# A change to a kernel

A Trainium2 kernel in raw Bass. Each change is traced through the code before it is run; then its result is given, and at the end why.

## The inputs

The reference program's inputs, by name, type and shape:

~~~text
L0_attn_x: float32 [16, 256, 128]
L0_attn_W_qkv: float32 [128, 384]
L0_attn_ln_gamma: float32 [8]
L0_attn_ln_beta: float32 [8]
L0_attn_W_proj: float32 [128, 128]
L0_attn_b_proj: float32 [128]
L0_ffn_Wqkv: float32 [6, 128, 3072]
L0_ffn_q_scale: float32 [6, 64]
L0_ffn_k_scale: float32 [6, 64]
L0_ffn_Wo: float32 [6, 1024, 128]
L0_ffn_ln_g: float32 [6, 128]
L0_ffn_ln_b: float32 [6, 128]
L0_ffn_W1: float32 [6, 128, 682]
L0_ffn_b1: float32 [6, 682]
L0_ffn_W2: float32 [6, 341, 128]
L0_ffn_b2: float32 [6, 128]
~~~

## The kernel

This version passes the check below. Parts that the changes do not touch are left out, as marked.

~~~python
import numpy as np
import concourse.bass as bass
from concourse import mybir
from contextlib import ExitStack
F32 = mybir.dt.float32
F32R = mybir.dt.float32r
I32 = mybir.dt.int32
ALU = mybir.AluOpType
ACT = mybir.ActivationFunctionType
AX = mybir.AxisListType
P = 128
SEQS, LEN, DM = 16, 256, 128
TOKENS = SEQS * LEN
BLOCKS = LEN // P
TILES = TOKENS // P
W1N, H1, DH1 = 64, 16, 8
DEPTH, HEADS, DH, WIN = 6, 16, 64, 32
INNER = HEADS * DH
PAIRS = HEADS // 2
UNIT = 512
KEYS = 2 * WIN
RING = 4
NBLOCKS = SEQS * BLOCKS
NORMS = 2 * HEADS + BLOCKS
QK_SCALE = 8.0
LN_EPS = 1e-5
HID = int(DM * 4 * 2 / 3)
# ... lines 28 to 32 left out
LN_IN_SCALE = 65536.0
HALF_LOG = 5.545177444479562
def consts():
    half = np.arange(0, DH, 2, dtype=np.float32)
# ... lines 37 to 42 left out
    scale = (base[None, :].astype(np.float32) ** power[:, None]).astype(np.float32)
    scale = np.concatenate([scale, scale], -1)
    sign = np.concatenate([-np.ones(DH // 2), np.ones(DH // 2)]).astype(np.float32)
    cos, sin = np.cos(freqs), np.sin(freqs)
    rot = np.stack([QK_SCALE * cos * scale, QK_SCALE * sin * scale * sign,
                    cos / scale, sin / scale * sign]).astype(np.float32)
    rot = rot.reshape(4, BLOCKS, P, DH).transpose(2, 0, 1, 3).copy()
    i, j = np.arange(P)[:, None], np.arange(KEYS)[None, :]
    seen = (i % WIN <= j) & (j <= i % WIN + WIN)
# ... lines 52 to 60 stand in the diff
    with ctx:
        def sb(name, shape, dt=F32):
            return ctx.enter_context(nc.sbuf_tensor(name, shape, dt))
        def sem(name):
            return ctx.enter_context(nc.semaphore(name))
        X1 = sb("X1", [P, TILES, DM])
# ... lines 67 to 77 stand in the diff
        wo_sb = sb("wo_sb", [P, PAIRS, DM])
        w1_raw = sb("w1_raw", [P, 2 * HID])
# ... lines 80 to 89 left out
        sq = sb("sq", [P, 2, INNER])
        ts = sb("ts", [P, 2, INNER])
        qk = sb("qk", [P, 2, 2, INNER])
# ... lines 93 to 96 left out
        qT = sb("qT", [P, PAIRS, 4, 2 * WIN])
        kT = sb("kT", [P, PAIRS, WIN + LEN])
        VA = sb("VA", [P, RING, INNER])
        VB = sb("VB", [P, RING, INNER])
        Sx = sb("Sx", [P, 2, PAIRS, 2, KEYS])
        mx = sb("mx", [P, 2, HEADS])
        den = sb("den", [P, 2, HEADS])
        rden = sb("rden", [P, 2, HEADS])
        PT = sb("PT", [P, PAIRS, P])
        oT = sb("oT", [P, PAIRS, P])
# ... lines 107 to 116 left out
        PA0, PA1, PB, PC = (ctx.enter_context(nc.psum_tensor(f"pair{i}", [P, 1024], F32)) for i in range(4))
        banks = [x[:, k * 512:(k + 1) * 512] for x in (PA0, PA1, PB, PC) for k in range(2)]
        STEP = {
            "q_done": 1, "k_done": 1, "v_done": 1, "squared": 2, "rotated": 2, "summed": 2, "guarded": 1, "ln_done": 1,
            "seeded": 1, "newton": 3, "normed": 1, "added": 2, "scaled": 2, "qkT_done": 2, "qkT_kept": 2, "s_done": 1,
# ... lines 122 to 124 left out
        PER_SEQ = {
            "xs_hi": 2, "xs_ready": 2, "turned": 1, "measured": 1, "averaged": 1, "centred": 1, "varied": 1, "xn_done": 1,
            "turned_back": 1, "x_kept": 1, "low_done": 1, "w1_done": 3, "gelu_done": 3, "gated": 3, "w2_done": 1, "x_done": 1,
# ... lines 128 to 140 stand in the diff
        ENGINES = 4
        PHASE_AHEAD = ENGINES + 1
        def meet(e, number):
            e.drain().then_inc(S["phase"], 1)
# ... lines 145 to 163 stand in the diff
        def rep(ap, n, inner):
            return ap.rearrange("p (o d) -> p o d", o=1).broadcast_to([P, n, inner])
        def h3(ap, d):
            return ap.rearrange("p (n d) -> p n d", d=d)
        V_ = nc.vector
        T_ = nc.tensor
        A_ = nc.scalar
        G_ = nc.gpsimd
        def mm(out, lhsT, rhs, start=True, stop=True, **k):
# ... lines 173 to 391 stand in the diff
            def at(self, t):
                self.t = t
                return self
            def times(self, n):
                if isinstance(self.turn, int):
                    return self.turn * n
                if n not in self.known:
                    self.known[n] = self.e.snap(self.turn * n)
# ... lines 400 to 424 left out
        def steps(e, step):
# ... lines 426 to 435 left out
        def project(pair, high, low, first):
# ... lines 437 to 449 left out
        def step_pe(e, pl):
# ... lines 451 to 454 left out
            if pl.has(0):
# ... lines 456 to 469 left out
                project(one, high, low, 0).then_inc(S["q_done"], 1)
# ... lines 471 to 494 left out
            if pl.has(3):
# ... lines 496 to 501 left out
                for a in range(PAIRS):
                    for w, values in enumerate((VB, VA)):
                        for pair in range(2):
                            for odd in range(2):
                                rows = slice(pair * KEYS, (pair + 1) * KEYS)
                                head = 2 * a + odd
                                to = pair * UNIT + a * KEYS + w * WIN
# ... lines 509 to 525 left out
            if q is not None:
# ... lines 527 to 533 left out
                for c, (lo, size) in enumerate(HTILE):
# ... lines 535 to 540 left out
                    for k in (1, 0):
                        at = slice(k * HID + lo, k * HID + lo + size)
                        to = bank[0:size, (1 - k) * LEN:(2 - k) * LEN]
# ... lines 544 to 579 left out
            if pl.has(1):
# ... lines 581 to 588 left out
                for a in range(PAIRS):
                    for pair in range(2):
                        for w in range(2):
                            key0 = bb * P + (2 * pair + w) * WIN
                            to = a * P + pair * KEYS
# ... lines 594 to 839 left out
        def step_pool(e, pl):
# ... lines 841 to 879 left out
            if pl.norms(0):
                e.wait_ge(S["seeded"], blocks(pl, "seeded", 0, 1))
                G_.tensor_tensor(rnt[:, :], ss[:, :], rn0[:, :], ALU.mult).then_inc(S["newton"], 1)
                e.wait_ge(S["newton"], blocks(pl, "newton", 0, 1))
                G_.tensor_tensor(rnt[:, :], rnt[:, :], rn0[:, :], ALU.mult).then_inc(S["newton"], 1)
                e.wait_ge(S["newton"], blocks(pl, "newton", 0, 2))
                apart(e)
                G_.tensor_scalar(rnt[:, :], rnt[:, :], -0.5, 1.5, ALU.mult, ALU.add).then_inc(S["newton"], 1)
# ... lines 888 to 892 left out
                G_.tensor_tensor(rn[:, now, :], rnt[:, :], rn0[:, :], ALU.mult).then_inc(S["normed"], 1)
        def step_sp(sp, pl):
            t, r, b = pl.t, pl.t % RING, pl.t % BLOCKS
            turn = pl.turn
            if not pl.last and t == DRAIN:
# ... lines 898 to 905 left out
                sp.dma_start(w1_raw[:, :], fw1[turn + 1, :, :]).then_inc(S["fw1_loaded"], 16)
# ... lines 907 to 924 left out
            if q is not None:
# ... lines 926 to 931 left out
                sp.dma_start(xf[0:64, q % 2, :], xT[0:64, at:at + LEN]).then_inc(S[f"xf{q % 2}"], 16)
                sp.dma_start(xf[64:P, q % 2, 1:LEN], xT[64:P, at:at + LEN - 1]).then_inc(S[f"xf{q % 2}"], 16)
            if pl.has(0):
                shift_values(sp, pl)
        def shift_values(sp, pl):
# ... lines 937 to 943 left out
            sp.dma_start(VB[WIN:P, r, :], VA[0:P - WIN, r, :]).then_inc(done, 16)
            if b == 1:
                sp.dma_start(VB[0:WIN, r, :], VA[P - WIN:P, r - 1, :]).then_inc(done, 16)
# ... lines 947 to 950 left out
        def finish(e, who):
            with e.Fori(0, GROUPS) as i:
                if who == "act":
                    e.wait_ge(S["o_t"], i + 1)
                    A_.activation(o_in, xT[:, bass.ds(i * GROUP, GROUP)], ACT.Copy).then_inc(S["o_copied"], 1)
                if who == "pe":
                    e.wait_ge(S["o_copied"], i + 1)
                    e.wait_ge(S["o_sum"], i + 1)
                    for t in range(NT):
                        last = tr(FT1[0][:, t * P:(t + 1) * P], o_in[:, t * P:(t + 1) * P])
                    last.then_inc(S["o_t"], 1)
                if who == "dve":
                    e.wait_ge(S["o_t"], i + 2)
                    V_.tensor_tensor(X1[:, bass.ds(i * NT, NT), :], X1[:, bass.ds(i * NT, NT), :],
                                     h3(FT1[0][:, :], P), ALU.add).then_inc(S["o_sum"], 1)
        def clear(dve):
            V_.memset(kT[:, :, 0:WIN], 0.0)
            V_.memset(qT[:, :, :, :], 0.0)
            for r in range(0, RING, BLOCKS):
                V_.memset(VB[0:WIN, r, :], 0.0)
            for x in (xs_h, xs_l):
                V_.memset(x[64:P, :, 0:1].bitcast(F32), 0.0)
            V_.memset(xf[64:P, :, 0:1], 0.0)
# ... lines 974 to 983 stand in the diff
            sp.dma_start(w2_sb[:, :, :].rearrange("p a b -> p (a b)"), fw2[0, :, :]).then_inc(S["w2_loaded"], 16)
# ... lines 985 to 988 left out
            sp.dma_start(w1_raw[:, :], fw1[0, :, :]).then_inc(S["fw1_loaded"], 16)
            steps(sp, step_sp)
            o = out.rearrange("(t p) d -> p t d", p=P)
            for i in range(GROUPS):
                sp.wait_ge(S["o_sum"], i + 2)
                sp.dma_start(o[:, i * NT:(i + 1) * NT, :], X1[:, i * NT:(i + 1) * NT, :]).then_inc(S["stored"], 16)
            sp.wait_ge(S["stored"], 16 * GROUPS)
# ... lines 996 to 1009 stand in the diff
            steps(pool, step_pool)
# ... lines 1011 to 1022 stand in the diff
                round_x(act, first, q)
            steps(act, step_act)
            meet(act, 2)
# ... lines 1026 to 1033 stand in the diff
            meet(dve, 2)
# ... lines 1035 to 1042 stand in the diff
            meet(pe, 2)
            finish(pe, "pe")
def kernel(L0_attn_x, L0_attn_W_qkv, L0_attn_ln_gamma, L0_attn_ln_beta, L0_attn_W_proj, L0_attn_b_proj, L0_ffn_Wqkv,
           L0_ffn_q_scale, L0_ffn_k_scale, L0_ffn_Wo, L0_ffn_ln_g, L0_ffn_ln_b, L0_ffn_W1, L0_ffn_b1, L0_ffn_W2,
           L0_ffn_b2):
    import concourse.bacc as bacc
# ... lines 1049 to 1056 stand in the diff
    vectors = np.zeros((DEPTH, P, 10), np.float32)
    vectors[:, :, 0], vectors[:, :, 1], vectors[:, :, 8] = a(L0_ffn_ln_g), a(L0_ffn_ln_b), a(L0_ffn_b2)
    for k in range(2):
        for j, (lo, size) in enumerate(HTILE):
            vectors[:, :size, 2 + 3 * k + j] = a(L0_ffn_b1)[:, k * HID + lo:k * HID + lo + size]
    c_rot, c_small = consts()
    w = a(L0_ffn_Wqkv)
    arrays = {
        "x_in": a(L0_attn_x).reshape(TOKENS, DM),
# ... lines 1066 to 1082 left out
~~~

## The check

Each version is built for the chip and then run in the instruction-level simulator with its race detector on. The run must end, and the outputs must be finite and agree with the reference within bounds. A version can fail by a data race, a semaphore race, a deadlock, NaN or inf, wrong values, a read of memory that it has not written, or a refusal by the build. The simulator fills memory that was never written with NaN and refuses most reads of bytes that still belong to an earlier tile. The race detector takes semaphore waits and drains, with what follows from them, as order. Queue order serves between TensorE's matmuls and transposes, except in the row-tile case below; on another engine it does not order a compute instruction's write after an earlier compute instruction's read, whatever the distance. It also counts as data races, when nothing orders them, two engines on one PSUM bank and 32-partition quadrant, reads included; two matmuls from different row tiles of one tiling mode into one bank and quadrant; and two Pool instructions in which different Q7 cores both read or both write the same 16 partitions, the cores being counted from each operand's start partition. A wait on an engine's compute instruction covers its earlier compute instructions. Most reads of SBUF or PSUM bytes last written under another tensor's name are refused, padding included.

## Change 1, to the kernel above

~~~diff
--- before.py
+++ after.py
@@ -52,9 +52,8 @@
     first = seen & ((i >= 2 * WIN) | (j >= WIN))
     mask = np.where(np.concatenate([first, seen, seen, seen], 1), 0.0, -NEG)
     ident = np.eye(P)
-    head_mask = (np.arange(P)[:, None] // DH1 == np.arange(H1)[None, :])
-    parity = (np.arange(P)[:, None] // W1N == (np.arange(P)[None, :] // DH1) % 2)
-    small = np.concatenate([mask, ident, head_mask, parity], 1).astype(np.float32)
+    own_head = (np.arange(P)[:, None] % W1N // DH1 == np.arange(H1 // 2)[None, :])
+    small = np.concatenate([mask, ident, own_head], 1).astype(np.float32)
     return rot.reshape(P, -1), small
 def build(nc, x_in, w_first, wqkv, wo, qkscale, fw1, fw2, vectors, c_rot, c_small, out):
     ctx = ExitStack()
@@ -67,11 +66,10 @@
         xT = sb("xT", [P, TOKENS])
         rot = sb("rot", [P, 4, BLOCKS, DH])
         MW = BLOCKS * 2 * KEYS
-        small = sb("small", [P, MW + P + H1 + P])
+        small = sb("small", [P, MW + P + H1 // 2])
         mask = small[:, 0:MW]
         ident = small[:, MW:MW + P]
-        head_mask = small[:, MW + P:MW + P + H1]
-        parity = small[:, MW + P + H1:]
+        own_head = small[:, MW + P:]
         wq_raw = sb("wq_raw", [P, 3 * INNER])
         wq_h = sb("wq_h", [P, 3 * INNER], F32R)
         wq_l = sb("wq_l", [P, 3 * INNER], F32R)
@@ -128,13 +126,21 @@
         }
         LOADS = ("wq_loaded", "qks_loaded", "wo_loaded", "fw1_loaded", "w2_loaded", "g_loaded", "b1_loaded", "b2_loaded")
         PARTS = ("wq_high", "wq_low_q", "wq_low_k", "wq_low_v", "tabled", "w1_high", "w1_ready")
-        S = {n: sem(n) for n in (*STEP, *PER_SEQ, *LOADS, *PARTS, "xf0", "xf1", "vb0", "vb1", "vb2", "vb3", "phase", "loaded",
-                                 "stored", "lane0", "lane1", "lane2", "lane3", "opened", "o_copied", "o_t", "o_sum", "zeroed",
+        ONCE = ("w_loaded", "c_loaded", "rot_loaded", "x_in0", "x_in1", "x_in2", "x_in3", "w_summed", "w_meant", "w_centred", "v_zeroed", "v_cleared")
+        FIRST = {
+            "a_stats": 1, "a_aggr": 1, "a_xn": 1, "a_xT_done": 1, "a_xT_kept": 1, "a_qkv_done": 1, "a_squared": 1, "a_v_kept": 2,
+            "a_summed": 1, "a_eps": 2, "a_ln": 1, "a_seed": 1, "a_newton": 3, "a_normed": 1, "a_biased": 1, "a_qkn": 1,
+            "a_qkT_done": 1, "a_q_kept": 1, "a_k_kept": 1, "a_spread": 1, "a_scored": 1, "a_maxed": 1, "a_shifted": 1,
+            "a_exp": 1, "a_pT_done": 1, "a_pT_kept": 1, "a_pv_done": 1, "a_inverse": 1, "a_divided": 1, "a_oT_done": 1,
+            "a_oT_kept": 1, "a_y_done": 1, "a_resid": 1, "a_stats2": 1, "a_aggr2": 1, "a_z": 1, "a_zT_done": 1, "a_zT_kept": 1,
+        }
+        S = {n: sem(n) for n in (*STEP, *PER_SEQ, *LOADS, *PARTS, *ONCE, *FIRST, "xf0", "xf1", "vb0", "vb1", "vb2", "vb3", "phase",
+                                 "stored", "opened", "o_copied", "o_t", "o_sum", "zeroed",
                                  "cleared", "waited")}
         def apart(e):
             e.sem_inc(S["waited"], 1)
         def give_ahead(e):
-            for n in ("lane0", "lane1", "lane2", "lane3", "o_t", "o_sum"):
+            for n in ("o_t", "o_sum"):
                 e.sem_inc(S[n], 1)
             e.sem_inc(S["phase"], PHASE_AHEAD)
             e.sem_inc(S["x_done"], SEQS)
@@ -145,19 +151,12 @@
             e.wait_ge(S["phase"], number * ENGINES + PHASE_AHEAD)
             apart(e)
         block = ctx.enter_context(nc.Block())
-        LANES = 4
         w_qkv = w1_raw[:, 0:3 * P]
         w_proj = w1_raw[:, 3 * P:4 * P]
         bias_out = w1_raw[:, 4 * P:5 * P]
-        gamma_beta = w1_raw[:, 5 * P:5 * P + 2 * DH1]
-        WIDE = H1 * W1N
+        gamma, beta = w1_raw[:, 5 * P:5 * P + 1], w1_raw[:, 5 * P + 1:5 * P + 2]
         flat = lambda x: (x.rearrange("p a b c -> p (a b c)") if len(x.shape) == 4
                           else x.rearrange("p a b -> p (a b)"))
-        lane_large = [(x[:, 0:2 * WIDE], x[:, 2 * WIDE:3 * WIDE], x[:, 3 * WIDE:4 * WIDE])
-                      for x in (flat(VA[:, :, :]), flat(VB[:, :, :]), flat(qk[:, :, :, :]))]
-        lane_large.append((flat(kT[:, :, :])[:, 0:2 * WIDE], flat(PT[:, :, :]), flat(oT[:, :, :])))
-        lane_small = [x[:, k, :] for x in (sq, ts) for k in range(2)]
-        lane_stats = flat(qT[:, :, :, :])
         vec_half = sb("vec_half", [P, 1])
         def bc(ap, n, inner):
             return ap.rearrange("p (n o) -> p n o", o=1).broadcast_to([P, n, inner])
@@ -173,219 +172,322 @@
             return T_.matmul(out, lhsT, rhs, start=start, stop=stop, **k)
         def tr(out, in_, idn=None):
             return T_.transpose(out, in_, ident if idn is None else idn)
-        STAGE1_STEPS = (
-            "statistics", "aggregate", "epsilon", "log", "seed", "newton1", "newton2", "newton3", "normalise",
-            "transpose", "keep", "keep_twice", "project", "values", "sums", "means", "centre", "squares",
-            "square_sums", "head_epsilon", "head_log", "head_seed", "head_newton1", "head_newton2", "head_newton3",
-            "head_normalise", "gamma", "beta", "transpose_qk", "keep_q", "spread_k0", "spread_k1", "scores",
-            "maximum0", "maximum1", "subtract0", "subtract1", "exp", "row_sums", "inverse_sums",
-            "transpose_p0", "keep_p0", "transpose_p1", "keep_p1", "weigh_values", "divide", "transpose_o", "keep_o",
-            "project_out", "add_bias", "residual", "statistics_2", "aggregate_2", "epsilon_2", "log_2", "seed_2",
-            "newton1_2", "newton2_2", "newton3_2", "normalise_2", "transpose_2", "keep_2")
-        N1 = len(STAGE1_STEPS)
-        class Lane:
-            def __init__(self, lane):
-                large, small_ = lane_large[lane], lane_small[lane]
-                self.number, self.done = lane, S[f"lane{lane}"]
-                self.a, self.b = self.pair = banks[2 * lane:2 * lane + 2]
-                self.kx = large[0].rearrange("p (w k) -> p w k", w=2)
-                self.s, self.p = large[1:]
-                self.pt = self.s
-                self.xn, self.xnT = self.p[:, 0:P], self.p[:, P:2 * P]
-                self.qk, self.qk2, self.sq = (self.p[:, 2 * P * k:2 * P * (k + 1)] for k in (1, 2, 3))
-                self.v = small_[:, 0:2 * P]
-                self.twice = small_[:, 2 * P:4 * P]
-                self.o, self.oT, self.z, self.qT = (small_[:, k * P:(k + 1) * P] for k in (4, 5, 6, 7))
-                st = lane_stats[:, lane * 144:(lane + 1) * 144]
-                self.st6, self.mv, self.mu, self.variance = st[:, 0:6], st[:, 6:8], st[:, 6:7], st[:, 7:8]
-                self.inverse, self.scratch = st[:, 8:9], st[:, 9:10]
-                self.head_mean, self.head_var, self.head_inv = (st[:, 16 + 32 * k:48 + 32 * k] for k in range(3))
-                self.rsum, self.rden = st[:, 112:128], st[:, 128:144]
-        lanes = [Lane(lane) for lane in range(LANES)]
-        NH = 2 * H1
-        HALVES = [slice(0, H1 // 2), slice(H1 // 2, H1)]
-        def stage1(e, engine):
-            with e.Fori(0, TILES // LANES) as i:
-                def before(step):
-                    return i * N1 + (STAGE1_STEPS.index(step) + 1)
-                engine(e, before, [e.snap(i * LANES + lane) for lane in range(LANES)])
-        def root_act(e, before, v, scratch, y, log, seed):
-            for L in lanes:
-                e.wait_ge(L.done, before(log))
-                A_.activation(scratch(L), v(L), ACT.Ln, scale=LN_IN_SCALE).then_inc(L.done, 1)
-            for L in lanes:
-                e.wait_ge(L.done, before(seed))
-                A_.activation(y(L), scratch(L), ACT.Exp, scale=-0.5, bias=vec_half[:, 0:1]).then_inc(L.done, 1)
-        def root_dve(e, before, v, scratch, y, steps):
-            for L in lanes:
-                e.wait_ge(L.done, before(steps[0]))
-                V_.scalar_tensor_tensor(scratch(L), v(L), -0.5, y(L), ALU.mult, ALU.mult).then_inc(L.done, 1)
-            for L in lanes:
-                e.wait_ge(L.done, before(steps[1]))
-                V_.tensor_tensor(scratch(L), scratch(L), y(L), ALU.mult).then_inc(L.done, 1)
-            for L in lanes:
-                e.wait_ge(L.done, before(steps[2]))
-                V_.scalar_tensor_tensor(y(L), scratch(L), 1.5, y(L), ALU.add, ALU.mult).then_inc(L.done, 1)
-        def layernorm_dve(e, before, tile, dst, suffix):
-            for L in lanes:
-                e.wait_ge(L.done, before("statistics" + suffix))
-                apart(e)
-                V_.bn_stats(L.st6, X1[:, tile[L.number], :]).then_inc(L.done, 1)
-            for L in lanes:
-                e.wait_ge(L.done, before("aggregate" + suffix))
-                apart(e)
-                V_.bn_aggr(L.mv, L.st6).then_inc(L.done, 1)
-            for L in lanes:
-                e.wait_ge(L.done, before("epsilon" + suffix))
-                V_.tensor_scalar(L.variance, L.variance, LN_EPS, None, ALU.add).then_inc(L.done, 1)
-            root_dve(e, before, lambda L: L.variance, lambda L: L.scratch, lambda L: L.inverse,
-                     ["newton%d%s" % (k, suffix) for k in (1, 2, 3)])
-            for L in lanes:
-                e.wait_ge(L.done, before("normalise" + suffix))
-                V_.tensor_scalar(dst(L), X1[:, tile[L.number], :], L.mu, L.inverse,
-                                 ALU.subtract, ALU.mult).then_inc(L.done, 1)
-        def stage1_dve(e, before, tile):
-            layernorm_dve(e, before, tile, lambda L: L.xn, "")
-            for L in lanes:
-                e.wait_ge(L.done, before("values"))
-                V_.tensor_tensor(h3(L.v, P), h3(L.b[:, 0:2 * P], P), rep(parity, 2, P), ALU.mult).then_inc(L.done, 1)
-            for L in lanes:
-                e.wait_ge(L.done, before("sums"))
-                V_.tensor_reduce(L.head_mean, h3(L.a[:, 0:2 * P], DH1), axis=AX.X, op=ALU.add).then_inc(L.done, 1)
-            for L in lanes:
-                e.wait_ge(L.done, before("means"))
-                V_.tensor_scalar(L.head_mean, L.head_mean, 1.0 / DH1, None, ALU.mult).then_inc(L.done, 1)
-            for L in lanes:
-                e.wait_ge(L.done, before("centre"))
-                V_.tensor_tensor(h3(L.qk, DH1), h3(L.a[:, 0:2 * P], DH1), bc(L.head_mean, NH, DH1),
-                                 ALU.subtract).then_inc(L.done, 1)
-            for L in lanes:
-                e.wait_ge(L.done, before("square_sums"))
-                V_.tensor_reduce(L.head_var, h3(L.sq, DH1), axis=AX.X, op=ALU.add).then_inc(L.done, 1)
-            for L in lanes:
-                e.wait_ge(L.done, before("head_epsilon"))
-                V_.tensor_scalar(L.head_var, L.head_var, 1.0 / DH1, LN_EPS, ALU.mult, ALU.add).then_inc(L.done, 1)
-            root_dve(e, before, lambda L: L.head_var, lambda L: L.head_mean, lambda L: L.head_inv,
-                     ["head_newton%d" % k for k in (1, 2, 3)])
-            for L in lanes:
-                e.wait_ge(L.done, before("head_normalise"))
-                V_.tensor_tensor(h3(L.qk2, DH1), h3(L.qk, DH1), bc(L.head_inv, NH, DH1), ALU.mult).then_inc(L.done, 1)
-            for L in lanes:
-                e.wait_ge(L.done, before("gamma"))
-                V_.tensor_tensor(h3(L.qk, DH1), h3(L.qk2, DH1), rep(gamma_beta[:, 0:DH1], NH, DH1),
-                                 ALU.mult).then_inc(L.done, 1)
-            for L in lanes:
-                e.wait_ge(L.done, before("beta"))
-                V_.tensor_tensor(h3(L.qk2, DH1), h3(L.qk, DH1), rep(gamma_beta[:, DH1:2 * DH1], NH, DH1),
-                                 ALU.add).then_inc(L.done, 1)
-            for w in range(2):
-                for L in lanes:
-                    e.wait_ge(L.done, before("spread_k%d" % w))
-                    V_.tensor_tensor(h3(L.kx[:, w, :], W1N), rep(L.a[:, w * W1N:(w + 1) * W1N], H1, W1N),
-                                     bc(head_mask, H1, W1N), ALU.mult).then_inc(L.done, 1)
-            for half, heads in enumerate(HALVES):
-                for L in lanes:
-                    e.wait_ge(L.done, before("maximum%d" % half))
-                    V_.tensor_reduce(L.rsum[:, heads], h3(L.pair[half][:, :], W1N), axis=AX.X,
-                                     op=ALU.max).then_inc(L.done, 1)
-            for half, heads in enumerate(HALVES):
-                for L in lanes:
-                    e.wait_ge(L.done, before("subtract%d" % half))
-                    V_.tensor_tensor(h3(L.s[:, half * UNIT:(half + 1) * UNIT], W1N), h3(L.pair[half][:, :], W1N),
-                                     bc(L.rsum[:, heads], H1 // 2, W1N), ALU.subtract).then_inc(L.done, 1)
-            for L in lanes:
-                e.wait_ge(L.done, before("row_sums"))
-                V_.tensor_reduce(L.rsum, h3(L.p, W1N), axis=AX.X, op=ALU.add).then_inc(L.done, 1)
-            for L in lanes:
-                e.wait_ge(L.done, before("inverse_sums"))
-                V_.reciprocal(L.rden, L.rsum).then_inc(L.done, 1)
-            for L in lanes:
-                e.wait_ge(L.done, before("divide"))
-                V_.tensor_tensor(h3(L.o, DH1), h3(L.a[:, 0:P], DH1), bc(L.rden, H1, DH1), ALU.mult).then_inc(L.done, 1)
-            for L in lanes:
-                e.wait_ge(L.done, before("residual"))
-                V_.tensor_tensor(X1[:, tile[L.number], :], L.a[:, 0:P], L.xn, ALU.add).then_inc(L.done, 1)
-            layernorm_dve(e, before, tile, lambda L: L.z, "_2")
-        def stage1_pool(e, before, tile):
-            for L in lanes:
-                e.wait_ge(L.done, before("add_bias"))
-                G_.tensor_tensor(L.xn, X1[:, tile[L.number], :], bias_out, ALU.add).then_inc(L.done, 1)
-        def stage1_act(e, before, tile):
-            root_act(e, before, lambda L: L.variance, lambda L: L.scratch, lambda L: L.inverse, "log", "seed")
-            for L in lanes:
-                e.wait_ge(L.done, before("keep"))
-                A_.activation(L.xnT, L.b[:, 0:P], ACT.Copy).then_inc(L.done, 1)
-            for L in lanes:
-                e.wait_ge(L.done, before("keep_twice"))
-                A_.activation(L.twice.rearrange("p (w r t) -> p w r t", w=2, r=2),
-                              L.b[:, 0:P].rearrange("p (w o t) -> p w o t", w=2, o=1)
-                              .broadcast_to([P, 2, 2, W1N]), ACT.Copy).then_inc(L.done, 1)
-            for L in lanes:
-                e.wait_ge(L.done, before("squares"))
-                A_.activation(L.sq, L.qk, ACT.Square).then_inc(L.done, 1)
-            root_act(e, before, lambda L: L.head_var, lambda L: L.head_mean, lambda L: L.head_inv, "head_log", "head_seed")
-            for L in lanes:
-                e.wait_ge(L.done, before("keep_q"))
-                A_.activation(L.qT, L.b[:, 0:P], ACT.Copy).then_inc(L.done, 1)
-            for L in lanes:
-                e.wait_ge(L.done, before("exp"))
-                A_.activation(L.p, L.s, ACT.Exp).then_inc(L.done, 1)
-            for half in range(2):
-                for L in lanes:
-                    e.wait_ge(L.done, before("keep_p%d" % half))
-                    A_.activation(L.pt[:, half * UNIT:(half + 1) * UNIT], L.pair[half][:, :],
-                                  ACT.Copy).then_inc(L.done, 1)
-            for L in lanes:
-                e.wait_ge(L.done, before("keep_o"))
-                A_.activation(L.oT, L.b[:, 0:P], ACT.Copy).then_inc(L.done, 1)
-            root_act(e, before, lambda L: L.variance, lambda L: L.scratch, lambda L: L.inverse, "log_2", "seed_2")
-            for L in lanes:
-                e.wait_ge(L.done, before("keep_2"))
-                A_.activation(xT[:, bass.ds(e.snap(tile[L.number] * P), P)], L.b[:, 0:P], ACT.Copy).then_inc(L.done, 1)
-        def stage1_pe(e, before, tile):
-            for L in lanes:
-                e.wait_ge(L.done, before("transpose"))
-                tr(L.b[:, 0:P], L.xn).then_inc(L.done, 1)
-            for L in lanes:
-                e.wait_ge(L.done, before("project"))
-                mm(L.a[:, 0:2 * P], L.xnT, w_qkv[:, 0:2 * P])
+        HALF1 = H1 // 2
+        WIDE1 = H1 * W1N
+        NV = DH1 + 1
+        NN = 2 * H1 + 2
+        V_RING = 6
+        own = flat(VB[:, :, :])
+        xn = own[:, 0:2 * P].rearrange("p (r c) -> p r c", r=2)
+        xnT = own[:, 2 * P:4 * P].rearrange("p (r c) -> p r c", r=2)
+        qkn = own[:, 4 * P:8 * P].rearrange("p (r c) -> p r c", r=2)
+        qT1 = own[:, 8 * P:10 * P].rearrange("p (r c) -> p r c", r=2)
+        z1 = own[:, 10 * P:12 * P].rearrange("p (r c) -> p r c", r=2)
+        sq1, kT1, o1, oT1 = own[:, 12 * P:14 * P], own[:, 14 * P:15 * P], own[:, 15 * P:16 * P], own[:, 16 * P:17 * P]
+        wc = flat(ts[:, :, :])[:, 0:2 * P]
+        w_mean = flat(ts[:, :, :])[:, 2 * P:2 * P + 2 * H1]
+        v1 = flat(VA[:, :, :])[:, 0:V_RING * 2 * H1 * NV].rearrange("p (r w c) -> p r w c", r=V_RING, w=2)
+        kx1 = flat(sq[:, :, :]).rearrange("p (r c) -> p r c", r=2)
+        sx1 = Sx[:, :, :, :, :].rearrange("p r a w k -> p r (a w k)")
+        pT1 = flat(PT[:, :, :])
+        st = flat(qk[:, :, :, :])
+        ss1, var1, ln1, y1, nt1 = st[:, 0:2 * H1], st[:, 40:40 + NN], st[:, 80:80 + NN], st[:, 120:120 + NN], st[:, 160:160 + NN]
+        rn1 = st[:, 200:280].rearrange("p (r c) -> p r c", r=2)
+        mv1 = st[:, 280:288].rearrange("p (r k c) -> p r k c", r=2, k=2)
+        st6, st6b = st[:, 288:294], st[:, 296:302]
+        mx1, rden1 = st[:, 304:304 + H1], st[:, 320:320 + H1]
+        B_S, B_PT, B_IN, B_OUT = PB, PA1, banks[6], banks[7]
+        xnT_b, qkT_b, zT_b = B_IN[:, 0:P], B_IN[:, P:3 * P], B_IN[:, 3 * P:4 * P]
+        o_b = B_OUT[:, 0:H1 * NV].rearrange("p (n d) -> p n d", d=NV)
+        oT_b, y_b = B_OUT[:, 2 * P:3 * P], B_OUT[:, 3 * P:4 * P]
+        def qkv_b(i):
+            return banks[i % 2]
+        def nth(name, i, k=None):
+            return FIRST[name] * i + (FIRST[name] if k is None else k)
+        def tile(i):
+            return 0 <= i < TILES
+        def norm(s):
+            return 0 <= s < TILES + 8
+        def first_stage(e, step):
+            for s in range(-1, TILES + 9):
+                step(e, s)
+        def prepare(dve):
+            V_.memset(st[:, 0:336], 1.0)
+            V_.memset(v1[:, :, :, :], 0.0).then_inc(S["v_zeroed"], 1)
+            dve.wait_ge(S["v_zeroed"], 1)
+            ones = v1[:, :, :, :].rearrange("p r w (n d) -> p r w n d", d=2 * NV)
+            for r in range(V_RING):
+                V_.memset(ones[0:W1N, r, :, :, DH1], 1.0)
+                last = V_.memset(ones[W1N:P, r, :, :, NV + DH1], 1.0)
+            last.then_inc(S["v_cleared"], 1)
+            dve.wait_ge(S["w_loaded"], 16)
+            V_.tensor_reduce(w_mean, h3(w_qkv[:, 0:2 * P], DH1), axis=AX.X, op=ALU.add).then_inc(S["w_summed"], 1)
+            dve.wait_ge(S["w_summed"], 1)
+            V_.tensor_scalar(w_mean, w_mean, 1.0 / DH1, None, ALU.mult).then_inc(S["w_meant"], 1)
+            dve.wait_ge(S["w_meant"], 1)
+            V_.tensor_tensor(h3(wc, DH1), h3(w_qkv[:, 0:2 * P], DH1), bc(w_mean, 2 * H1, DH1), ALU.subtract).then_inc(S["w_centred"], 1)
+            dve.wait_ge(S["v_cleared"], 1)
+        def first_dve(e, s):
+            i = s - 7
+            if tile(i):
+                e.wait_ge(S["a_biased"], nth("a_biased", i))
+                e.wait_ge(S["a_y_done"], nth("a_y_done", i))
+                if tile(i + 1):
+                    e.wait_ge(S["a_pv_done"], nth("a_pv_done", i + 1))
+                V_.tensor_tensor(X1[:, i, :], y_b, X1[:, i, :], ALU.add).then_inc(S["a_resid"], 1)
+            if norm(s - 1):
+                e.wait_ge(S["a_eps"], nth("a_eps", s - 1))
+            i = s - 2
+            if tile(i):
+                e.wait_ge(S["a_squared"], nth("a_squared", i))
+                V_.tensor_reduce(ss1, h3(sq1, DH1), axis=AX.X, op=ALU.add).then_inc(S["a_summed"], 1)
+            i = s - 7
+            if tile(i):
+                e.wait_ge(S["a_resid"], nth("a_resid", i))
+                if tile(i - 1):
+                    e.wait_ge(S["a_aggr2"], nth("a_aggr2", i - 1))
+                V_.bn_stats(st6b, X1[:, i, :]).then_inc(S["a_stats2"], 1)
+                e.wait_ge(S["a_stats2"], nth("a_stats2", i))
+                if tile(i - 2):
+                    e.wait_ge(S["a_z"], nth("a_z", i - 2))
+                V_.bn_aggr(mv1[:, (s + 1) % 2, 1, :], st6b).then_inc(S["a_aggr2"], 1)
+            i = s - 4
+            if tile(i):
+                e.wait_ge(S["a_scored"], nth("a_scored", i))
+                if tile(i - 1):
+                    e.wait_ge(S["a_shifted"], nth("a_shifted", i - 1))
+                V_.tensor_reduce(mx1, h3(B_S[:, :], W1N), axis=AX.X, op=ALU.max).then_inc(S["a_maxed"], 1)
+            i = s - 6
+            if tile(i):
+                e.wait_ge(S["a_pv_done"], nth("a_pv_done", i))
+                if tile(i - 1):
+                    e.wait_ge(S["a_divided"], nth("a_divided", i - 1))
+                V_.reciprocal(rden1, o_b[:, :, DH1]).then_inc(S["a_inverse"], 1)
+                e.wait_ge(S["a_inverse"], nth("a_inverse", i))
+                if tile(i - 1):
+                    e.wait_ge(S["a_oT_done"], nth("a_oT_done", i - 1))
+                V_.tensor_tensor(h3(o1, DH1), o_b[:, :, 0:DH1], bc(rden1, H1, DH1), ALU.mult).then_inc(S["a_divided"], 1)
+            i = s - 4
+            if tile(i):
+                e.wait_ge(S["a_maxed"], nth("a_maxed", i))
+                if tile(i - 2):
+                    e.wait_ge(S["a_pT_done"], nth("a_pT_done", i - 2))
+                V_.tensor_tensor(h3(sx1[:, i % 2, :], W1N), h3(B_S[:, :], W1N), bc(mx1, H1, W1N),
+                                 ALU.subtract).then_inc(S["a_shifted"], 1)
+            i = s + 1
+            if tile(i):
+                if i % 8 == 0:
+                    e.wait_ge(S[f"x_in{i // 8}"], 16)
+                if tile(i - 1):
+                    e.wait_ge(S["a_aggr"], nth("a_aggr", i - 1))
+                V_.bn_stats(st6, X1[:, i, :]).then_inc(S["a_stats"], 1)
+                e.wait_ge(S["a_stats"], nth("a_stats", i))
+                if tile(i - 2):
+                    e.wait_ge(S["a_xn"], nth("a_xn", i - 2))
+                V_.bn_aggr(mv1[:, i % 2, 0, :], st6).then_inc(S["a_aggr"], 1)
+            if norm(s):
+                e.wait_ge(S["a_normed"], nth("a_normed", s))
+            i = s
+            if tile(i):
+                if tile(i - 2):
+                    e.wait_ge(S["a_xT_done"], nth("a_xT_done", i - 2))
+                V_.tensor_scalar(xn[:, i % 2, :], X1[:, i, :], mv1[:, s % 2, 0, 0:1], rn1[:, s % 2, 2 * H1:2 * H1 + 1],
+                                 ALU.subtract, ALU.mult).then_inc(S["a_xn"], 1)
+            i = s - 2
+            if tile(i):
+                e.wait_ge(S["a_v_kept"], nth("a_v_kept", i))
+                if tile(i - 2):
+                    e.wait_ge(S["a_qkT_done"], nth("a_qkT_done", i - 2))
+                V_.tensor_tensor(h3(qkn[:, i % 2, :], DH1), h3(qkv_b(i)[:, 0:2 * P], DH1), bc(rn1[:, s % 2, 0:2 * H1], 2 * H1, DH1),
+                                 ALU.mult).then_inc(S["a_qkn"], 1)
+            i = s - 8
+            if tile(i):
+                if tile(i - 2):
+                    e.wait_ge(S["a_zT_done"], nth("a_zT_done", i - 2))
+                V_.tensor_scalar(z1[:, i % 2, :], X1[:, i, :], mv1[:, s % 2, 1, 0:1], rn1[:, s % 2, 2 * H1 + 1:2 * H1 + 2],
+                                 ALU.subtract, ALU.mult).then_inc(S["a_z"], 1)
+        def first_pool(e, s):
+            if norm(s):
+                if tile(s - 2):
+                    e.wait_ge(S["a_summed"], nth("a_summed", s - 2))
+                if tile(s):
+                    e.wait_ge(S["a_aggr"], nth("a_aggr", s))
+                if tile(s - 8):
+                    e.wait_ge(S["a_aggr2"], nth("a_aggr2", s - 8))
+                if norm(s - 1):
+                    e.wait_ge(S["a_normed"], nth("a_normed", s - 1))
+                G_.tensor_scalar(var1[:, 0:2 * H1], ss1, LN_EPS, None, ALU.add).then_inc(S["a_eps"], 1)
+                G_.tensor_scalar(var1[:, 2 * H1:NN], mv1[:, s % 2, :, 1], LN_EPS, None, ALU.add).then_inc(S["a_eps"], 1)
+            i = s - 1
+            if tile(i):
+                e.wait_ge(S["a_xn"], nth("a_xn", i))
+                G_.tensor_tensor(X1[:, i, :], X1[:, i, :], bias_out, ALU.add).then_inc(S["a_biased"], 1)
+            if norm(s):
+                e.wait_ge(S["a_seed"], nth("a_seed", s))
+                G_.tensor_tensor(nt1, var1, y1, ALU.mult).then_inc(S["a_newton"], 1)
+                e.wait_ge(S["a_newton"], nth("a_newton", s, 1))
+                G_.tensor_tensor(nt1, nt1, y1, ALU.mult).then_inc(S["a_newton"], 1)
+                e.wait_ge(S["a_newton"], nth("a_newton", s, 2))
+                G_.tensor_scalar(nt1, nt1, -0.5, 1.5, ALU.mult, ALU.add).then_inc(S["a_newton"], 1)
+                e.wait_ge(S["a_newton"], nth("a_newton", s, 3))
+                if tile(s - 2):
+                    e.wait_ge(S["a_xn"], nth("a_xn", s - 2))
+                if tile(s - 4):
+                    e.wait_ge(S["a_qkn"], nth("a_qkn", s - 4))
+                if tile(s - 10):
+                    e.wait_ge(S["a_z"], nth("a_z", s - 10))
+                G_.tensor_tensor(rn1[:, s % 2, 0:NN], nt1, y1, ALU.mult).then_inc(S["a_normed"], 1)
+            i = s - 3
+            if tile(i):
+                e.wait_ge(S["a_k_kept"], nth("a_k_kept", i))
+                if tile(i - 2):
+                    e.wait_ge(S["a_scored"], nth("a_scored", i - 2))
                 for w in range(2):
-                    last = mm(L.b[:, w * P:(w + 1) * P], L.twice[:, w * P:(w + 1) * P], w_qkv[:, 2 * P:3 * P])
-                last.then_inc(L.done, 1)
-            for L in lanes:
-                e.wait_ge(L.done, before("transpose_qk"))
-                tr(L.b[:, 0:P], L.qk2[:, 0:P])
-                tr(L.a[:, 0:P], L.qk2[:, P:2 * P]).then_inc(L.done, 1)
-            for L in lanes:
-                e.wait_ge(L.done, before("scores"))
+                    last = G_.tensor_tensor(h3(kx1[:, i % 2, w * UNIT:(w + 1) * UNIT], W1N),
+                                            rep(kT1[:, w * W1N:(w + 1) * W1N], HALF1, W1N), bc(own_head, HALF1, W1N), ALU.mult)
+                last.then_inc(S["a_spread"], 1)
+        def first_act(e, s):
+            i = s - 1
+            if tile(i):
+                e.wait_ge(S["a_xT_done"], nth("a_xT_done", i))
+                if tile(i - 2):
+                    e.wait_ge(S["a_qkv_done"], nth("a_qkv_done", i - 2))
+                A_.activation(xnT[:, i % 2, :], xnT_b, ACT.Copy).then_inc(S["a_xT_kept"], 1)
+            if norm(s):
+                e.wait_ge(S["a_eps"], nth("a_eps", s))
+                if norm(s - 1):
+                    e.wait_ge(S["a_seed"], nth("a_seed", s - 1))
+                A_.activation(ln1, var1, ACT.Ln, scale=LN_IN_SCALE).then_inc(S["a_ln"], 1)
+                e.wait_ge(S["a_ln"], nth("a_ln", s))
+                if norm(s - 1):
+                    e.wait_ge(S["a_normed"], nth("a_normed", s - 1))
+                A_.activation(y1, ln1, ACT.Exp, scale=-0.5, bias=vec_half[:, 0:1]).then_inc(S["a_seed"], 1)
+            i = s - 5
+            if tile(i):
+                e.wait_ge(S["a_pT_done"], nth("a_pT_done", i))
+                if tile(i - 1):
+                    e.wait_ge(S["a_pv_done"], nth("a_pv_done", i - 1))
+                A_.activation(pT1, B_PT[:, :], ACT.Copy).then_inc(S["a_pT_kept"], 1)
+            i = s - 3
+            if tile(i):
+                e.wait_ge(S["a_qkT_done"], nth("a_qkT_done", i))
+                if tile(i - 1):
+                    e.wait_ge(S["a_spread"], nth("a_spread", i - 1))
+                A_.activation(kT1, qkT_b[:, P:2 * P], ACT.Identity, scale=gamma, bias=beta).then_inc(S["a_k_kept"], 1)
+                if tile(i - 2):
+                    e.wait_ge(S["a_scored"], nth("a_scored", i - 2))
+                A_.activation(qT1[:, i % 2, :], qkT_b[:, 0:P], ACT.Identity, scale=gamma, bias=beta).then_inc(S["a_q_kept"], 1)
+            i = s - 6
+            if tile(i):
+                e.wait_ge(S["a_oT_done"], nth("a_oT_done", i))
+                if tile(i - 1):
+                    e.wait_ge(S["a_y_done"], nth("a_y_done", i - 1))
+                A_.activation(oT1, oT_b, ACT.Copy).then_inc(S["a_oT_kept"], 1)
+            i = s - 4
+            if tile(i):
+                e.wait_ge(S["a_shifted"], nth("a_shifted", i))
+                A_.activation(sx1[:, i % 2, :], sx1[:, i % 2, :], ACT.Exp).then_inc(S["a_exp"], 1)
+            i = s - 1
+            if tile(i):
+                e.wait_ge(S["a_qkv_done"], nth("a_qkv_done", i))
+                if tile(i - 1):
+                    e.wait_ge(S["a_summed"], nth("a_summed", i - 1))
+                A_.activation(sq1, qkv_b(i)[:, 0:2 * P], ACT.Square, scale=float(DH1) ** -0.5).then_inc(S["a_squared"], 1)
+                if tile(i - V_RING):
+                    e.wait_ge(S["a_pv_done"], nth("a_pv_done", i - V_RING))
+                for odd in range(2):
+                    rows = slice(odd * W1N, (odd + 1) * W1N)
+                    new = qkv_b(i)[rows, 2 * P:4 * P].rearrange("p (w n h d) -> p w n h d", w=2, h=2, d=DH1)[:, :, :, odd, :]
+                    to = v1[rows, i % V_RING, :, :].rearrange("p w (n h d) -> p w n h d", h=2, d=NV)[:, :, :, odd, 0:DH1]
+                    A_.activation(to, new, ACT.Copy).then_inc(S["a_v_kept"], 1)
+            i = s - 9
+            if tile(i):
+                e.wait_ge(S["a_zT_done"], nth("a_zT_done", i))
+                A_.activation(xT[:, i * P:(i + 1) * P], zT_b, ACT.Copy).then_inc(S["a_zT_kept"], 1)
+        def first_pe(e, s):
+            i = s - 4
+            if tile(i):
+                e.wait_ge(S["a_spread"], nth("a_spread", i))
+                e.wait_ge(S["a_q_kept"], nth("a_q_kept", i))
+                if tile(i - 1):
+                    e.wait_ge(S["a_shifted"], nth("a_shifted", i - 1))
                 for w in range(2):
                     for half in range(2):
-                        last = mm(L.pair[half][w * W1N:(w + 1) * W1N, :], L.qT[:, w * W1N:(w + 1) * W1N],
-                                  L.kx[:, w, half * UNIT:(half + 1) * UNIT])
-                last.then_inc(L.done, 1)
-            for half in range(2):
-                for L in lanes:
-                    e.wait_ge(L.done, before("transpose_p%d" % half))
-                    for t in range(4):
-                        last = tr(L.pair[half][:, t * P:(t + 1) * P], L.p[:, (4 * half + t) * P:(4 * half + t + 1) * P])
-                    last.then_inc(L.done, 1)
-            for L in lanes:
-                e.wait_ge(L.done, before("weigh_values"))
-                for t in range(H1 // 2):
+                        rows = slice(half * W1N, (half + 1) * W1N)
+                        last = mm(B_S[w * W1N:(w + 1) * W1N, half * UNIT:(half + 1) * UNIT], qT1[rows, i % 2, w * W1N:(w + 1) * W1N],
+                                  kx1[rows, i % 2, w * UNIT:(w + 1) * UNIT])
+                last.then_inc(S["a_scored"], 1)
+            i = s - 1
+            if tile(i):
+                e.wait_ge(S["a_xn"], nth("a_xn", i))
+                if tile(s - 10):
+                    e.wait_ge(S["a_zT_kept"], nth("a_zT_kept", s - 10))
+                if tile(s - 4):
+                    e.wait_ge(S["a_q_kept"], nth("a_q_kept", s - 4))
+                tr(xnT_b, xn[:, i % 2, :]).then_inc(S["a_xT_done"], 1)
+            i = s - 5
+            if tile(i):
+                e.wait_ge(S["a_exp"], nth("a_exp", i))
+                if tile(i - 1):
+                    e.wait_ge(S["a_pT_kept"], nth("a_pT_kept", i - 1))
+                for a in range(HALF1):
+                    last = tr(B_PT[:, a * P:(a + 1) * P], sx1[:, i % 2, a * P:(a + 1) * P])
+                last.then_inc(S["a_pT_done"], 1)
+            i = s - 3
+            if tile(i):
+                e.wait_ge(S["a_qkn"], nth("a_qkn", i))
+                if tile(s - 1):
+                    e.wait_ge(S["a_xT_kept"], nth("a_xT_kept", s - 1))
+                elif tile(s - 10):
+                    e.wait_ge(S["a_zT_kept"], nth("a_zT_kept", s - 10))
+                if tile(i - 1):
+                    e.wait_ge(S["a_q_kept"], nth("a_q_kept", i - 1))
+                tr(qkT_b[:, 0:P], qkn[:, i % 2, 0:P])
+                tr(qkT_b[:, P:2 * P], qkn[:, i % 2, P:2 * P]).then_inc(S["a_qkT_done"], 1)
+            i = s - 6
+            if tile(i):
+                e.wait_ge(S["a_divided"], nth("a_divided", i))
+                if tile(i - 1):
+                    e.wait_ge(S["a_resid"], nth("a_resid", i - 1))
+                    e.wait_ge(S["a_oT_kept"], nth("a_oT_kept", i - 1))
+                tr(oT_b, o1).then_inc(S["a_oT_done"], 1)
+            i = s - 1
+            if tile(i):
+                e.wait_ge(S["a_xT_kept"], nth("a_xT_kept", i))
+                if tile(i - 2):
+                    e.wait_ge(S["a_qkn"], nth("a_qkn", i - 2))
+                    e.wait_ge(S["a_v_kept"], nth("a_v_kept", i - 2))
+                mm(qkv_b(i)[:, 0:2 * P], xnT[:, i % 2, :], wc)
+                for w in range(2):
+                    for copy in range(2):
+                        last = mm(qkv_b(i)[copy * W1N:(copy + 1) * W1N, (2 + w) * P:(3 + w) * P],
+                                  xnT[:, i % 2, w * W1N:(w + 1) * W1N], w_qkv[:, 2 * P:3 * P])
+                last.then_inc(S["a_qkv_done"], 1)
+            i = s - 9
+            if tile(i):
+                e.wait_ge(S["a_z"], nth("a_z", i))
+                if tile(s - 3):
+                    e.wait_ge(S["a_q_kept"], nth("a_q_kept", s - 3))
+                elif tile(i - 1):
+                    e.wait_ge(S["a_zT_kept"], nth("a_zT_kept", i - 1))
+                tr(zT_b, z1[:, i % 2, :]).then_inc(S["a_zT_done"], 1)
+            i = s - 6
+            if tile(i):
+                e.wait_ge(S["a_oT_kept"], nth("a_oT_kept", i))
+                mm(y_b, oT1, w_proj).then_inc(S["a_y_done"], 1)
+            i = s - 5
+            if tile(i):
+                e.wait_ge(S["a_pT_kept"], nth("a_pT_kept", i))
+                e.wait_ge(S["a_v_kept"], nth("a_v_kept", i))
+                if tile(i - 1):
+                    e.wait_ge(S["a_divided"], nth("a_divided", i - 1))
+                    e.wait_ge(S["a_oT_kept"], nth("a_oT_kept", i - 1))
+                for a in range(HALF1):
                     for w in range(2):
-                        last = mm(L.a[w * W1N:(w + 1) * W1N, t * 2 * DH1:(t + 1) * 2 * DH1],
-                                  L.pt[:, t * P + w * W1N:t * P + (w + 1) * W1N],
-                                  L.v[:, w * P + t * 2 * DH1:w * P + (t + 1) * 2 * DH1])
-                last.then_inc(L.done, 1)
-            for L in lanes:
-                e.wait_ge(L.done, before("transpose_o"))
-                tr(L.b[:, 0:P], L.o).then_inc(L.done, 1)
-            for L in lanes:
-                e.wait_ge(L.done, before("project_out"))
-                mm(L.a[:, 0:P], L.oT, w_proj).then_inc(L.done, 1)
-            for L in lanes:
-                e.wait_ge(L.done, before("transpose_2"))
-                tr(L.b[:, 0:P], L.z).then_inc(L.done, 1)
+                        last = mm(B_OUT[w * W1N:(w + 1) * W1N, a * 2 * NV:(a + 1) * 2 * NV],
+                                  pT1[:, a * P + w * W1N:a * P + (w + 1) * W1N],
+                                  v1[:, i % V_RING, w, a * 2 * NV:(a + 1) * 2 * NV])
+                last.then_inc(S["a_pv_done"], 1)
         class Place:
             def __init__(self, e, turn, last=False):
                 self.e, self.turn, self.last, self.known = e, turn, last, {}
@@ -974,10 +1076,14 @@
             V_.memset(ss[:, :], 1.0).then_inc(S["cleared"], 1)
         @block.sync
         def _(sp):
-            for dst, src in ((X1[:, :, :], x_in.rearrange("(t p) d -> p t d", p=P)), (small[:, :], c_small),
-                             (w1_raw[:, 0:w_first.shape[1]], w_first),
-                             (rot[:, :, :, :].rearrange("p a b c -> p (a b c)"), c_rot)):
-                sp.dma_start(dst, src).then_inc(S["loaded"], 16)
+            tiles_in = x_in.rearrange("(t p) d -> p t d", p=P)
+            sp.dma_start(X1[:, 0:8, :], tiles_in[:, 0:8, :]).then_inc(S["x_in0"], 16)
+            sp.dma_start(w1_raw[:, 0:w_first.shape[1]], w_first).then_inc(S["w_loaded"], 16)
+            sp.dma_start(small[:, :], c_small).then_inc(S["c_loaded"], 16)
+            sp.dma_start(X1[:, 8:16, :], tiles_in[:, 8:16, :]).then_inc(S["x_in1"], 16)
+            sp.dma_start(X1[:, 16:24, :], tiles_in[:, 16:24, :]).then_inc(S["x_in2"], 16)
+            sp.dma_start(X1[:, 24:32, :], tiles_in[:, 24:32, :]).then_inc(S["x_in3"], 16)
+            sp.dma_start(rot[:, :, :, :].rearrange("p a b c -> p (a b c)"), c_rot).then_inc(S["rot_loaded"], 16)
             sp.dma_start(wq_raw[:, :], wqkv[0, :, :]).then_inc(S["wq_loaded"], 16)
             sp.dma_start(qks[:, :, :].rearrange("p a b -> p (a b)"), qkscale[0, :, :]).then_inc(S["qks_loaded"], 16)
             sp.dma_start(wo_sb[:, :, :].rearrange("p a b -> p (a b)"), wo[0, :, :]).then_inc(S["wo_loaded"], 16)
@@ -996,14 +1102,16 @@
         @block.gpsimd
         def _(pool):
             give_ahead(pool)
-            pool.wait_ge(S["loaded"], 64)
             G_.memset(eps[:, :], LN_EPS)
             G_.memset(vec_half[:, :], HALF_LOG).then_inc(S["zeroed"], 1)
             first = Place(pool, 0).at(0)
+            pool.wait_ge(S["w_loaded"], 16)
+            pool.wait_ge(S["c_loaded"], 16)
+            first_stage(pool, first_pool)
+            pool.wait_ge(S["rot_loaded"], 16)
             tables(pool, first, 0, G_.tensor_tensor)
             for k in range(3):
                 rest_of_projection(pool, first, 0, k, G_.tensor_tensor)
-            stage1(pool, stage1_pool)
             meet(pool, 1)
             pool.wait_ge(S["cleared"], 1)
             rest_of_x(pool, first, 0)
@@ -1011,12 +1119,13 @@
             meet(pool, 2)
         @block.scalar
         def _(act):
-            act.wait_ge(S["loaded"], 64)
             act.wait_ge(S["zeroed"], 1)
             A_.preload_act_table_set("natural_log_exp_and_others")
             first = Place(act, 0).at(0)
+            act.wait_ge(S["w_loaded"], 16)
+            act.wait_ge(S["v_cleared"], 1)
+            first_stage(act, first_act)
             round_projections(act, first, 0)
-            stage1(act, stage1_act)
             meet(act, 1)
             act.wait_ge(S["cleared"], 1)
             for q in range(2):
@@ -1026,8 +1135,8 @@
             finish(act, "act")
         @block.vector
         def _(dve):
-            dve.wait_ge(S["loaded"], 64)
-            stage1(dve, stage1_dve)
+            prepare(dve)
+            first_stage(dve, first_dve)
             meet(dve, 1)
             clear(dve)
             steps(dve, step_dve)
@@ -1035,8 +1144,9 @@
             finish(dve, "dve")
         @block.tensor
         def _(pe):
-            pe.wait_ge(S["loaded"], 64)
-            stage1(pe, stage1_pe)
+            pe.wait_ge(S["c_loaded"], 16)
+            pe.wait_ge(S["w_centred"], 1)
+            first_stage(pe, first_pe)
             meet(pe, 1)
             pe.wait_ge(S["cleared"], 1)
             steps(pe, step_pe)
@@ -1049,8 +1159,8 @@
     from concourse.bass_utils import run_bass_kernel_spmd
     a = lambda x: np.ascontiguousarray(x)
     wide = lambda x: np.broadcast_to(a(x)[None, :], (P, x.shape[0]))
-    first = np.concatenate([a(L0_attn_W_qkv), a(L0_attn_W_proj), wide(L0_attn_b_proj), wide(L0_attn_ln_gamma),
-                            wide(L0_attn_ln_beta)], 1)
+    first = np.concatenate([a(L0_attn_W_qkv), a(L0_attn_W_proj), wide(L0_attn_b_proj),
+                            np.tile(a(L0_attn_ln_gamma), H1)[:, None], np.tile(a(L0_attn_ln_beta), H1)[:, None]], 1)
     scales = np.stack([a(L0_ffn_q_scale), a(L0_ffn_k_scale)], 1).reshape(DEPTH, 1, 2 * DH)
     w2 = np.zeros((DEPTH, 3 * P, DM), np.float32)
     w2[:, :HID] = a(L0_ffn_W2)
~~~

### Trace

1. The hunks in order.
 - `consts`: `head_mask` and `parity` become `own_head` (8 columns); `small` narrows.
 - `build`: the `small` width and views follow.
 - Semaphores: `loaded` and `lane0..3` go; `ONCE` (12) and `FIRST` (38) come; `give_ahead` loses the lanes.
 - Views: the lane buffers go; `own` (VB), `v1` (VA), `wc`/`w_mean` (ts), `kx1` (sq), `sx1` (Sx), `pT1` (PT) and `st` (qk) come.
 - Stage: the `Fori` lanes become an unrolled pipeline, s = -1..40. PSUM: qkv in banks 0/1, `B_PT` 2/3, `B_S` 4/5, `B_IN` 6, `B_OUT` 7.
 - Engine blocks: split loads, new first waits; `tables`, `rest_of_projection` and `round_projections` move after the stage.
 - Host: gamma and beta become per-partition columns.

2. Shapes. `MW` = 2·2·64 = 256, so `small` is 256+128+8, as concatenated. `w_first` is 640+2 = 642 wide, inside 2·HID = 682. `own` ends at 17·128 = 2176 of 4096; `v1` needs 6·2·16·9 = 1728 of 4096; `wc` and `w_mean` end at 288 of 2048; `kx1` is 2·1024. `st` is memset to 336, and its last view ends there. All fit.

3. First writers. `V_.memset(st[:, 0:336], 1.0)` precedes the memset that increments `v_zeroed`; the wait on that covers both. At s=0 Pool reads `ss1` before any sum: its wait on `a_aggr` ≥ 1 covers the memset, so the value is 1.0. `v1` is zeroed, then ones are written after `v_zeroed`; ACT waits `v_cleared` before writing values. X1 is first read by `bn_stats` after `x_in{i // 8}`. Pool waits `w_loaded` and `c_loaded` (bias, `own_head`), ACT `w_loaded` (gamma, beta) and `zeroed` (`vec_half`), PE `c_loaded` and `w_centred`. `rot_loaded` is waited before `tables`. Every operand of the new stage has a writer ahead of it.

4. Arithmetic. `wc` is W minus its per-head mean, so the projection is already centred. `sq1` uses scale 8^-0.5, so its sum over 8 is the variance. After the transpose partition p is head·8+d, matching `np.tile(gamma, 16)`. In scores, rows half·64.. and `own_head` (p%64//8 == n) give head half·8+n at column half·512+n·64+key. Transposing 128 columns gives two heads by 64 keys; `v1` rows 0-63 hold the even head at columns 0..7 with a one at 8, rows 64-127 the odd head at 9..16 with a one at 17. Thus `o_b[:, :, DH1]` is the row sum. Values agree with the old formula.

5. Do two row tiles meet in one bank? Scores with `rows` 0-63 write `half*UNIT` = 0 (bank 4), rows 64-127 write bank 5, and nothing else uses `B_S`. The PSUM page of the Trainium skill forbids different row tiles on one bank and quadrant; here each bank has one row tile. Closed. PV and v use all 128 rows, with different column tiles.

6. Bank 6: PE writes xT, qkT, zT; ACT reads all three. At s=20: xT(19) waits `a_zT_kept`(10) and `a_q_kept`(16), the previous turn's reads. qkT(17) waits `a_xT_kept`(19). zT(11) waits `a_q_kept`(17). At s=33 xT is absent and qkT(30) takes the `elif`, `a_zT_kept`(23). At s=35 qkT is absent and zT(26) waits `a_zT_kept`(25), which follows `q_kept`(31) on ACT. No write meets a read.

7. Bank 7 has three engines. At s=20: PE oT(14) waits `a_divided`(14), `a_resid`(13), `a_oT_kept`(13). y(14) waits `a_oT_kept`(14). pv(15) waits `a_divided`(14) and `a_oT_kept`(14). At s=21 DVE's residual for 14 reads `y_b`: could pv(15), issued after y(14), still be writing? The wait `a_pv_done`(i+1 = 15) answers that. Next PE oT(15) waits `a_resid`(14). DVE's reciprocal(15) waits `pv_done`(15), itself after `oT_kept`(14), so ACT and DVE stay apart. For tile 31 `tile(i + 1)` is false and no pv(32) exists.

8. Banks 0/1: PE qkv(i) waits `a_qkn`(i-2) and `a_v_kept`(i-2); ACT reads after `a_qkv_done`; DVE's `qkn` waits both `a_v_kept` increments (2i+2). One reader engine at a time. Banks 2/3: transposes wait `a_pT_kept`(i-1). Banks 4/5: scores wait `a_shifted`(i-1).

9. SBUF rings. The VectorE page of the Trainium skill warns that its DRAIN does not make a same-engine read after write safe, and in the check queue order does not serve on DVE for rewrites either, so conflicting DVE pairs need a wait or an explicit drain.
 - `st6` to aggr: `a_stats`; rewriting: `a_aggr`(i-1). `st6b` likewise.
 - `mv1[:, i % 2, 0]`: aggr(i) at s=i-1 waits `a_xn`(i-2), and `a_eps`(i-2) was waited at the top of that turn. `mv1[.., 1]` waits `a_z`(i-2); its slot (s+1)%2 equals the slot that norm s+1 reads.
 - `rn1[s % 2]`: Pool waits `a_xn`(s-2), `a_qkn`(s-4), `a_z`(s-10).
 - `xn` by `a_xT_done`(i-2), `qkn` by `a_qkT_done`(i-2), `z1` by `a_zT_done`(i-2), `sx1` by `a_pT_done`(i-2), `kx1` and `qT1` by `a_scored`(i-2), `v1` by `a_pv_done`(i-6), `sq1` by `a_summed`(i-1).
 - `X1[:, i]`: Pool's bias waits `a_xn`(i); DVE's sum waits `a_biased`; z follows via `a_normed`.

10. Pool against itself. `var1` is rewritten after `a_normed`(s-1), which follows ACT's Ln. The Newton steps each wait the one before, and the first waits `a_seed`, which follows `a_eps`. All Pool operands of the new stage start at partition 0, so each core keeps its own 16 partitions; none is in PSUM.

11. Deadlock? At turn s, PE's scores need only turn s-1 results; xT needs `a_xn`(s-1), also earlier. ACT's `xT_kept` then frees Ln, which needs Pool's `a_eps`(s), which needs `a_summed`(s-2): DVE reaches it after `a_resid`, using PE results of s-1. DVE's max needs of this turn only scores(s-4), first on PE. Its division needs pv(s-6) from turn s-1, so oT(s-6) on PE proceeds; ACT passes `pT_kept`, `q_kept`, `oT_kept` in PE's order, and exp needs `a_shifted`, after the division on DVE. qkv precedes zT, y and pv on PE and waits for none of ACT's later work. No cycle. At s=40 only zT(31) and its copy remain; norm ends at 39, where z(31) is made.

12. Semaphores. Each new one has one incrementing engine, or one DMA; waits ask for the full count per tile. The printed names plus plausible left-out ones stay under the 256 on the core, of which some are reserved.

13. `apart(e)` preceded `bn_stats` in the old loop, where waits took register values; now waits are constants and it is absent. The Trainium skill does not say that such an instruction needs it. Its purpose is not printed, so this stays a small doubt.

14. Moved work. Of `tables` and `round_projections`, only `tables` may overlap other engines' last turns; both could overlap stage one before. Whether one borrows `Sx`, newly used here, or whether a new name such as `xn` shadows a tensor, lies in left-out lines. After `meet` the drains order the stage against `clear`. `kT`, `qT` and `oT` are no longer written by stage one: `clear` memsets all of `qT` and the left edge of `kT`; the writers of the rest are left out.

15. Weighing. No fault is found in the printed lines. The riskiest access is DVE's `y_b` read in bank 7 beside the next pv, closed by `e.wait_ge(S["a_pv_done"], nth("a_pv_done", i + 1))`. The remaining doubt is the left-out lines and the dropped `apart`. The forecast is a pass.

Verdict before the run: it passes the check (chance of passing: 77 in 100).

### Result

The version passed the check.

## Why change 1 passed

A near version failed with a data race:

~~~text
RaceCondition: Single-core race (core 0)
WRITE(VA) without proper synchronization with prior op WRITE(VA) which is DVE instruction #1, but this WRITE is only synchronized with DVE instructions through #0.
Prior Instruction I-7914 : DVE Memset out=[dt.float32@VA_set:[[4096, 128], [1, 1728]]] mode=Const constant=0 
Current Instruction I-7916 : DVE Memset out=[dt.float32@VA_set+8:[[4096, 64], [18, 16]]] mode=Const constant=1065353216 
~~~

From that version to this one (the hunks that bear on the fault; 4 others are left out):

~~~diff
--- before.py
+++ after.py
@@ -127,5 +127,5 @@
         LOADS = ("wq_loaded", "qks_loaded", "wo_loaded", "fw1_loaded", "w2_loaded", "g_loaded", "b1_loaded", "b2_loaded")
         PARTS = ("wq_high", "wq_low_q", "wq_low_k", "wq_low_v", "tabled", "w1_high", "w1_ready")
-        ONCE = ("w_loaded", "c_loaded", "rot_loaded", "x_in0", "x_in1", "x_in2", "x_in3", "w_summed", "w_meant", "w_centred", "v_cleared")
+        ONCE = ("w_loaded", "c_loaded", "rot_loaded", "x_in0", "x_in1", "x_in2", "x_in3", "w_summed", "w_meant", "w_centred", "v_zeroed", "v_cleared")
         FIRST = {
             "a_stats": 1, "a_aggr": 1, "a_xn": 1, "a_xT_done": 1, "a_xT_kept": 1, "a_qkv_done": 1, "a_squared": 1, "a_v_kept": 2,
@@ -213,6 +213,7 @@
                 step(e, s)
         def prepare(dve):
-            V_.memset(v1[:, :, :, :], 0.0)
             V_.memset(st[:, 0:336], 1.0)
+            V_.memset(v1[:, :, :, :], 0.0).then_inc(S["v_zeroed"], 1)
+            dve.wait_ge(S["v_zeroed"], 1)
             ones = v1[:, :, :, :].rearrange("p r w (n d) -> p r w n d", d=2 * NV)
             for r in range(V_RING):
~~~

The most fragile place that a run exposes is `prepare`. One VectorE memset zeroes all 1728 columns of `v1`, and later memsets on the same engine put ones into columns of the same bytes. The line that keeps them apart is `dve.wait_ge(S["v_zeroed"], 1)`, against the increment on the zeroing memset.

The near version had neither. Its zeroing memset carried no increment, and only the memset of `st` stood between it and the first ones. The message names that pair: I-7914 writes 128 partitions by 1728 with 0. I-7916 writes 64 partitions from offset 8, which is `DH1`, as 16 elements at step 18, which is `2 * NV`. The constant 1065353216 is 1.0.

The deciding rule comes from the message: a write must be synchronized with the earlier overlapping write, even on one engine, TensorE's matmuls and transposes apart. The Trainium skill measures the related read-after-write case between two consecutive VectorE instructions as unsafe without a wait, says that one VectorE instruction between them also removes it, and gives no measurement for two writes; harm on a chip is not run. Now `st` is cleared first, and the one wait covers both memsets.

The other added waits, such as `a_aggr2`, `a_shifted` and `a_normed`, order reused scratch. What happens without each of them is not run.

The trace in hindsight. The forecast was right. Step 3 decided the demonstrated risk: "ones are written after `v_zeroed`" is the order that the near version lacked. Steps 6 to 10 give the waits for the PSUM banks and the main reused buffers, and those waits are in the code. Two sentences are too wide, without harm to the forecast. Step 5 says that nothing else uses `B_S`, but DVE reads it for the maximum and the subtraction; only the claim about row tiles holds. Step 12 says that waits ask for the full count per tile, but the Pool waits on `a_newton` also ask for counts 1 and 2 of its 3, to order the Newton steps. Step 15 ranked the `y_b` read in bank 7 as riskiest; its wait on `a_pv_done` does hold, but the near run failed in `prepare`, so the ranking missed the weakest line. Steps 12 and 14 rested partly on left-out lines, for the semaphore total, name shadowing and moved work. The pass settles those for the checker, and also the doubt in step 13 over the dropped `apart(e)`.

To carry over. When a prologue fills a buffer and then overwrites part of it from the same VectorE queue, check that the first write or a later VectorE compute instruction increments a semaphore and that the engine waits on it before the second write, or that an explicit drain stands between the two writes.
